# A change to a kernel

A Trainium2 kernel in Tile. Each change is traced through the code before it is run; then its result is given, and at the end why.

## The kernel

This version passes the check below. Parts that the changes do not touch are left out, as marked.

~~~python
import math
from collections import deque
from contextlib import ExitStack, contextmanager
from functools import partial
import numpy as np
import concourse.bass as bass
import concourse.tile as tile
from concourse import mybir
from concourse._compat import with_exitstack
from concourse.masks import make_identity
F32 = mybir.dt.float32
I32 = mybir.dt.int32
# ... lines 13 to 16 left out
P = 128
B, T = 4, 1024
NB = T // P
NT = B * NB
H = 16
# ... lines 22 to 27 stand in the diff
BIG = 1e30
class Core:
    def __init__(self, ctx: ExitStack, tc: tile.TileContext):
        self.tc, self.nc = tc, tc.nc
        nc = tc.nc
        self.const = ctx.enter_context(tc.tile_pool(name="const", bufs=1))
        self.x = self.const.tile([P, NT, P], F32, name="x")
        self.ident = self.const.tile([P, P], F32, name="ident")
        make_identity(nc, self.ident)
        self.ones = self.const.tile([P, P], F32, name="ones")
        nc.gpsimd.memset(self.ones, 1.0)
        self.turn = 0
    @contextmanager
    def psum(self, name, singles, doubles):
        space = bass.MemoryType.PSUM
        with (
            self.tc.tile_pool(name=f"{name}_ps1", bufs=singles, space=space) as self.ps1,
            self.tc.tile_pool(name=f"{name}_ps2", bufs=doubles, space=space) as self.ps2,
        ):
            yield
# ... lines 48 to 51 left out
    def evacuate(self, out, in_):
        self.turn += 1
        if self.turn % 2:
            self.nc.scalar.copy(out, in_)
        else:
            self.nc.vector.tensor_copy(out, in_)
    def transpose(self, dst, srcs, scale=None):
        for i in range(0, len(srcs), 4):
            part = srcs[i : i + 4]
            ps = self.bank()
            for j, src in enumerate(part):
                self.nc.tensor.transpose(ps[:, j * P : (j + 1) * P], src, self.ident)
            n = len(part) * P
            if scale is None:
                self.evacuate(dst[:, i * P : i * P + n], ps[:, :n])
            else:
                self.nc.scalar.activation(dst[:, i * P : i * P + n], ps[:, :n], AF.Copy, scale=scale)
# ... lines 69 to 96 left out
    def normed(self, pool, b, bufs=2):
# ... lines 98 to 102 left out
    def load(self, pool, name, ap, engine=None):
        t = pool.tile(list(ap.shape), F32, tag=name, name=name)
        (engine or self.nc.sync).dma_start(t, ap)
        return t
    def add_to_x(self, t, ps):
        self.nc.vector.tensor_add(self.x[:, t, :], self.x[:, t, :], ps)
def gated_linear_attention(k: Core, wqf_d, wi_d, wo_rep_d, x_d, prepare, after):
    nc, tc = k.nc, k.tc
    scale = DK ** (-0.5)
    with tc.tile_pool(name="gla_w", bufs=1) as wp, tc.tile_pool(name="gla", bufs=2) as pool:
# ... lines 113 to 129 left out
        ready = {}
# ... lines 131 to 170 left out
        def values(b, j):
            v = k.banks()
            for c in range(2):
                nc.tensor.matmul(
                    v[:, c * 512 : (c + 1) * 512],
                    lhsT=wi_rep[:, j, :],
                    rhs=ready[b][0][:, c * 512 : (c + 1) * 512],
                    start=True,
                    stop=True,
                )
            return v
        columns = [(b, j) for b in range(B) for j in range(DK)]
        following = iter(())
        for _ in front(0):
# ... lines 185 to 187 left out
        for n in range(len(columns) + 2):
            if n < len(columns):
                b, j = columns[n]
                _, qT, aT, kT = ready[b]
# ... lines 192 to 198 left out
                if j == 0:
                    ahead = front(b + 1) if b + 1 < B else iter(())
                next(ahead, None)
                if j == DK - 1:
                    next(ahead, None)
                if n + 1 < len(columns):
                    coming = values(*columns[n + 1])
                s = pool.tile([P, T], F32, tag="s", name="s", bufs=4)
                nc.vector.tensor_tensor_scan(s, aT, u, 0.0, ALU.mult, ALU.add)
                nc.gpsimd.tensor_mul(s, qT, s)
                seen[n] = s
                for _ in range(3):
                    next(following, None)
            if n >= 2:
# ... lines 213 to 216 left out
                for t in range(NB):
                    cut = slice(t * P, (t + 1) * P)
                    nc.tensor.matmul(
                        out[b][:, cut], lhsT=s[:, cut], rhs=wo_rep[:, j, :], start=(j == 0 and t % 4 == 0),
                        stop=(j == DK - 1), skip_group_check=True,
                    )
                if j == DK - 1:
                    rows = k.x[:, b * NB : (b + 1) * NB, :].rearrange("p t d -> p (t d)")
                    nc.vector.tensor_add(rows, rows, out.pop(b))
                    for _ in following:
                        pass
                    following = after(pool, b)
# ... lines 229 to 235 stand in the diff
        self.beta = k.load(pool, "beta", beta_d)
        self.wi_d, self.wo_d = wi_d, wo_d
        self.less = pool.tile([P, NE], F32, name="less")
        nc.gpsimd.iota(
            self.less, [[1, NE]], base=-NE, channel_multiplier=0, allow_small_or_imprecise_dtypes=True
        )
        self.spare = pool.tile([P, NT], F32, name="spare")
        nc.gpsimd.iota(
            self.spare, [[P, NT]], base=NSLOT, channel_multiplier=1, allow_small_or_imprecise_dtypes=True
        )
        self.before = pool.tile([P, P], F32, name="before")
        nc.gpsimd.affine_select(
            out=self.before, in_=k.ones, pattern=[[1, P]], compare_op=ALU.is_ge, fill=0.0,
            base=-1, channel_multiplier=-1,
        )
        self.carry = pool.tile([P, NE, NB], F32, name="carry")
# ... lines 252 to 266 stand in the diff
                k.load(pool, f"wi{e}", self.wi_d[e]),
                k.load(pool, f"wo{e}", self.wo_d[e].rearrange("(c p) h -> p c h", p=P)),
            )
            for e in range(NE)
        ]
def dispatch(k: Core, m: Experts, pool, name, b, tags):
    nc = k.nc
# ... lines 274 to 279 stand in the diff
        nc.vector.memset(m.taken, 0.0)
        m.sent.clear()
    mv = tile_of("mv", [P, NB, 2])
    for t in range(NB):
# ... lines 284 to 286 left out
    yield
    var = mv[:, :, 1]
    ve = tile_of("ve", [P, 2, NB])
    r = tile_of("r", [P, 2, NB])
    c = tile_of("c", [P, 2, NB])
# ... lines 292 to 299 left out
    nc.vector.tensor_scalar(c, c, -0.5, 1.5, ALU.mult, ALU.add)
    nc.vector.tensor_mul(r, r, c)
    nc.vector.tensor_mul(r[:, 1], r[:, 1], r[:, 0])
    shift = tile_of("shift", [P, 2, NB])
    for i in range(2):
# ... lines 305 to 322 stand in the diff
    for t in range(NB):
        nc.tensor.matmul(
            lg_ps[:, t * NE : (t + 1) * NE], lhsT=zT[:, t * P : (t + 1) * P], rhs=m.gateT,
            start=True, stop=True,
        )
    lg = tile_of("lg", shape)
    nc.vector.tensor_copy(lg, lg_ps[:, : NB * NE].rearrange("p (t e) -> p t e", e=NE))
    top = tile_of("top")
    nc.vector.tensor_reduce(top, lg, AX.X, ALU.max)
    top_b = top.unsqueeze(2).to_broadcast(shape)
    less_b = m.less.unsqueeze(1).to_broadcast(shape)
    onehot = tile_of("onehot", shape)
    nc.vector.tensor_tensor(onehot, lg, top_b, ALU.is_equal)
    nc.vector.tensor_mul(onehot, onehot, less_b)
    who = tile_of("who")
    nc.vector.tensor_reduce(who, onehot, AX.X, ALU.min)
    nc.vector.tensor_tensor(onehot, less_b, who.unsqueeze(2).to_broadcast(shape), ALU.is_equal)
    nc.vector.tensor_tensor(lg, lg, top_b, ALU.subtract)
    nc.scalar.activation(lg, lg, AF.Exp)
    yield
    flat = onehot.rearrange("p t e -> p (t e)")
    ps = k.bank()
    n = NB * NE
    nc.tensor.matmul(ps[:, :n], lhsT=m.before, rhs=flat, start=True, stop=True)
    nc.tensor.matmul(ps[:, n : 2 * n], lhsT=k.ones, rhs=flat, start=True, stop=True)
# ... lines 348 to 354 stand in the diff
    nc.vector.tensor_sub(counts[:, 0], counts[:, 0], counts[:, 1])
    nc.vector.tensor_add(counts[:, 1, :, 0], counts[:, 1, :, 0], m.taken)
    nc.vector.tensor_tensor_scan(
        ranks.rearrange("p e t -> p (e t)"), m.carry.rearrange("p e t -> p (e t)"),
        counts[:, 1].rearrange("p e t -> p (e t)"), 0.0, ALU.mult, ALU.add,
    )
    nc.vector.tensor_copy(m.taken, ranks[:, :, NB - 1])
    yield
    nc.vector.tensor_add(ranks, ranks, counts[:, 0])
    nc.vector.tensor_mul(ranks, ranks, onehot.rearrange("p t e -> p e t"))
    rank = tile_of("rank")
# ... lines 366 to 372 stand in the diff
    to = tile_of("to")
    nc.vector.tensor_add(to, base, rank)
    nc.vector.tensor_sub(to, to, spare)
    nc.vector.tensor_mul(to, to, keep)
# ... lines 377 to 389 stand in the diff
        )
        k.tc.declare_no_dep(sent.ins, group=f"sent_{name}", reason="rows of their own")
        m.sent.append(sent.ins.name)
# ... lines 393 to 417 stand in the diff
    def inner(e, givenT):
        hps = k.banks()
        for c in range(NI // P):
            nc.tensor.matmul(
                hps[:, c * CAP : (c + 1) * CAP], lhsT=weights[e][0][:, c * P : (c + 1) * P], rhs=givenT,
                start=True, stop=True,
            )
        hid = pool.tile([P, NI // P, CAP], F32, tag="hid", name="hid")
        nc.scalar.activation(hid.rearrange("p c s -> p (c s)"), hps, AF.Gelu)
        return hid
    def outer(e, hid):
        ops = k.bank()
        for a in range(CAP // P):
            for c in range(NI // P):
                nc.tensor.matmul(
# ... lines 433 to 443 stand in the diff
        if e + 2 < NE:
            ready.append(turned(e + 2))
# ... lines 446 to 465 stand in the diff
        self.by_head = near > 1
        self.q = [pool.tile([P, T], F32R, name=f"{name}_q{i}") for i in range(held)]
# ... lines 468 to 476 stand in the diff
            for t in tiles:
                clear = clears.memset(t.bitcast(F32), value)
                for before in behind:
                    k.tc.add_manual_dep(
                        clear.ins, before,
                        mybir.DependencyInfo(mybir.DependencyClass.Sync, mybir.DependencyReason.DATA),
                    )
        with ExitStack() as stack:
            tmp = scratch or stack.enter_context(k.tc.tile_pool(name=f"{name}_set", bufs=1))
            full = tmp.tile([P, 2, P], F32, name="full")
            nc.gpsimd.memset(full, 0.0)
            nc.gpsimd.tensor_copy(full[:, 0, :], k.ident)
            nc.gpsimd.affine_select(
                out=full[:, 1, :], in_=full[:, 1, :], pattern=[[1, P]], compare_op=ALU.is_ge,
                fill=-BIG, base=0, channel_multiplier=-1,
            )
            low = tmp.tile([P, 2, P], F32R, name="low")
            nc.gpsimd.tensor_copy(low, full)
            for g in range(2):
                for a in range(2):
                    loads.dma_start(
# ... lines 498 to 501 left out
        nc.gpsimd.affine_select(
            out=self.mask, in_=self.mask, pattern=[[-1, 512]], compare_op=ALU.is_ge, fill=-BIG,
            base=512 - P, channel_multiplier=1,
        )
    def lay_out(self, b, which, hi, lo):
        rows = self.images[b % 2][which][:, self.at :, :].rearrange("h (d a) t -> h d a t", a=4)
        for a in range(4):
            part = (lo if a >= 2 else hi) if which == 0 else (lo if a % 2 else hi)
            self.k.nc.sync.dma_start(rows[:, :, a, :], part.bitcast(F32))
    def load(self, n):
        b, p = divmod(n, H // 2)
        for which, tiles in ((0, self.q), (1, self.k_)):
            skip = self.at if which or not self.by_head else 0
            for g in range(2):
                self.k.nc.sync.dma_start(
                    tiles[n % self.held].bitcast(F32)[64 * g + skip : 64 * g + self.at + 4 * DK, :],
                    self.images[b % 2][which][2 * p + g, skip:, :],
                )
    def product(self, out, n, g, queries, keys, stationary, last, stop=True):
        rows = slice(64 * g, 64 * g + self.rows + 2 * last)
# ... lines 522 to 525 left out
    def hide(self, ps, g):
        for a in range(2):
            part = self.halves[64 * g : 64 * g + 64, a]
# ... lines 529 to 532 left out
    def maxima(self, n, pool, steps):
        k, nc = self.k, self.k.nc
        nm = pool.tile([P, 2, 2, NB], F32, tag="nm", name="nm", bufs=3)
        for i, c in steps:
            cols = min(512, (i + 1) * P - 512 * c)
            for g in range(2):
# ... lines 539 to 543 left out
                to = nm[:, c, g, i : i + 1]
# ... lines 545 to 590 left out
        for _ in range(min(n, len(later))):
# ... lines 592 to 596 left out
    for _ in range(len(BY_QUERY) * 3):
        next(ahead, None)
    late = None
# ... lines 600 to 632 left out
    for part in late:
# ... lines 634 to 638 left out
def causal_attention(k: Core, pairs: Pairs, wq_d, wk_d, wv_d, wo_d, after):
# ... lines 640 to 642 left out
    with (
        tc.tile_pool(name="ca", bufs=1) as one,
        tc.tile_pool(name="ca_s", bufs=2) as two,
        tc.tile_pool(name="ca_e", bufs=4) as work,
        tc.tile_pool(name="ca_ps", bufs=4, space=space) as k.ps1,
        tc.tile_pool(name="ca_pse", bufs=1, space=space) as ps_e,
        tc.tile_pool(name="ca_pso", bufs=1, space=space) as ps_o,
    ):
# ... lines 651 to 655 left out
        def prologue(b):
            xnT = k.normed(two, b, 1)
            normal[b] = xnT
            for which, w in enumerate((wq, wk)):
                hi = two.tile([P, T], F32R, tag="hi", name="hi", bufs=1)
                lo = two.tile([P, T], F32R, tag="lo", name="lo", bufs=1)
                for c in range(2):
                    cut = slice(c * 512, (c + 1) * 512)
# ... lines 664 to 671 left out
        held = {}
        def values(b, r):
            v = two.tile([P, NB, 4, dv], F32, tag="v", name="v")
            held[b, r] = v
            def piece(t):
                ps = k.bank()
                for i in range(2):
                    nc.tensor.matmul(
                        ps[:, i * 256 : (i + 1) * 256],
                        lhsT=normal[b][:, (t + i) * P : (t + i + 1) * P],
                        rhs=wv[:, r * 256 : (r + 1) * 256],
                        start=True, stop=True,
                    )
                nc.scalar.copy(v[:, t : t + 2].rearrange("p t h d -> p (t h d)"), ps)
            return [partial(piece, t) for t in range(0, NB, 2)]
        def project(b, r, c, ctxt):
            acc = held["acc", c]
# ... lines 689 to 695 left out
        def add(b, c):
            ps = k.bank()
            for t in range(4):
                cut = slice(t * P, (t + 1) * P)
                nc.tensor.transpose(ps[:, cut], held["acc", c][:, cut], k.ident)
            at = b * NB + 4 * c
            rows = k.x[:, at : at + 4, :].rearrange("p t d -> p (t d)")
            nc.vector.tensor_add(rows, rows, ps)
        beside = deque()
        def follow(b):
            pieces = after(two, b)
            beside.extend([lambda: None, *([lambda: next(pieces, None)] * 12)])
        def consume(b, r, c, j, es):
            skip = max(j - 4 * c, 0) * P
            if j == 0:
                held["o"] = [ps_o.tile([P, 512], F32, tag=f"o{i}", name=f"o{i}") for i in range(2)]
                held["e"] = es
                if r == 0:
                    held["acc", c] = two.tile([P, 512], F32, tag=f"acc{c}", name=f"acc{c}", bufs=1)
            outs, v = held["o"], held[b, r]
            total = held["e"]
# ... lines 717 to 719 left out
            def product(which):
                for i in range(4):
                    nc.tensor.matmul(
                        outs[which][32 * i : 32 * i + 32, skip:],
                        lhsT=v[:, j, i, 32 * which : 32 * which + 32],
# ... lines 725 to 727 left out
            def first():
                product(0)
                if end:
                    nc.scalar.copy(raw[:, 0, :], outs[0])
            def second():
                product(1)
                if j:
                    for i in range(2):
                        to = total[i][:, :, skip:]
                        nc.gpsimd.tensor_add(to, to, es[i][:, :, : 512 - skip])
                if c == 0 and j == 0:
                    nb, nr = divmod(b * 4 + r + 1, 4)
                    if nb < B:
                        return values(nb, nr)
                if not end:
                    return
                nc.scalar.copy(raw[:, 1, :], outs[1])
                def sums():
# ... lines 746 to 751 left out
                    nc.scalar.copy(raw[:, 2, :], ps)
                def invert(t):
                    part = raw[:, 2, t * P : (t + 1) * P]
                    nc.vector.reciprocal(part, part)
                ctxt = two.tile([P, 2, 512], F32, tag="ctx", name="ctx")
# ... lines 757 to 760 left out
                todo.append(partial(project, b, r, c, ctxt))
                if r == 3:
                    todo.append(partial(add, b, c))
                    if c:
                        todo.append(partial(follow, b))
                return todo
            return first, second
        softmax_attention(
# ... lines 769 to 795 stand in the diff
        self.wk = k.load(pool, "aa_wk", wk_d)
        self.wv = k.load(pool, "aa_wv", wv_d)
        self.bq = k.load(pool, "aa_bq", bq_d)
        self.bk = k.load(pool, "aa_bk", bk_d)
        self.bv = k.load(pool, "aa_bv", bv_d)
        self.wo = k.load(pool, "aa_wo", wo_d)
        self.bo = k.load(pool, "aa_bo", bo_d)
        self.scale = k.load(pool, "aa_scale", temp_d.partition_broadcast(P))
def alibi_attention(k: Core, pairs: Pairs, weights: AlibiWeights):
    nc, tc = k.nc, k.tc
    space = bass.MemoryType.PSUM
    with (
        tc.tile_pool(name="aa", bufs=1) as one,
        tc.tile_pool(name="aa_s", bufs=2) as two,
        tc.tile_pool(name="aa_e", bufs=4) as work,
        tc.tile_pool(name="aa_ps", bufs=3, space=space) as k.ps1,
        tc.tile_pool(name="aa_pse", bufs=2, space=space) as ps_e,
        tc.tile_pool(name="aa_pso", bufs=1, space=space) as ps_o,
    ):
        wq, wk, wv, wo = weights.wq, weights.wk, weights.wv, weights.wo
        bq, bk, bv, bo, scale = weights.bq, weights.bk, weights.bv, weights.bo, weights.scale
        nc.vector.reciprocal(scale, scale)
        nc.vector.tensor_scalar_mul(scale, scale, 1.0 / math.sqrt(DK))
        ps = k.bank()
        nc.tensor.matmul(ps[:1, :P], lhsT=bv, rhs=wo, start=True, stop=True)
        nc.vector.tensor_add(bo, bo, ps[:1, :P])
        vs = [one.tile([P, NB, H, 32], F32, name=f"v{i}") for i in range(2)]
        def clear(v):
            nc.gpsimd.memset(v[:, :, :, DK:], 0.0)
            nc.gpsimd.memset(v[:, :, :, DK : DK + 1], 1.0)
        def prologue(b):
            xnT = k.normed(two, b, 1)
            for which, (w, bias) in enumerate(((wq, bq), (wk, bk))):
                hi = two.tile([P, T], F32R, tag="hi", name="hi", bufs=1)
                lo = two.tile([P, T], F32R, tag="lo", name="lo", bufs=1)
                for c in range(2):
                    cut = slice(c * 512, (c + 1) * 512)
# ... lines 833 to 855 left out
        held = {}
        def consume(b, r, c, j, es):
            skip = max(j - 4 * c, 0) * P
            end = j == 4 * c + 3
            if j == 0:
                held["o"] = ps_o.tile([P, 512], F32, tag="o", name="o")
                if r == 0:
                    held["ctx", c] = two.tile([P, 4, H, DK], F32, tag="ctx", name="ctx")
# ... lines 864 to 866 left out
            def second():
# ... lines 868 to 877 left out
                def divide():
                    ps = k.bank()
                    for i in range(4):
                        cut = slice(i * P, (i + 1) * P)
                        nc.tensor.transpose(ps[:, cut], o_sb[:, cut], k.ident)
                    got = ps.rearrange("p (t h d) -> p t h d", t=4, d=32)
                    sums = two.tile([P, 4, 4], F32, tag="sums", name="sums")
                    nc.vector.reciprocal(sums, got[:, :, :, DK])
                    nc.vector.tensor_mul(
                        ctxt[:, :, 4 * r : 4 * r + 4, :],
                        got[:, :, :, :DK],
                        sums.unsqueeze(3).to_broadcast([P, 4, 4, DK]),
# ... lines 890 to 893 left out
                def project():
# ... lines 895 to 900 left out
                    rows = k.x[:, at : at + 4, :].rearrange("p t d -> p (t d)")
                    nc.vector.tensor_add(rows, rows, ps)
# ... lines 903 to 905 left out
        softmax_attention(
            k, pairs, work, ps_e, 1.0, partial(pairs.maxima, pool=two, steps=BY_QUERY), prologue, consume,
            False, deque(),
        )
class Rotary:
    def __init__(self, k: Core, pool, wq_d, bq_d, wqs_d, bqs_d, wkkv_d, bkkv_d, wo_d, bo_d, cosT_d, sinT_d, cos_d, sin_d, block_d):
        self.k = k
        self.wq = k.load(pool, "ra_wq", wq_d)
        self.wqs = k.load(pool, "ra_wqs", wqs_d)
        self.wkkv = k.load(pool, "ra_wkkv", wkkv_d)
        self.bq = k.load(pool, "ra_bq", bq_d)
        self.bqs = k.load(pool, "ra_bqs", bqs_d)
# ... lines 918 to 928 stand in the diff
        xn = pool.tile([P, NB, P], F32, tag="ra_xn", name="ra_xn", bufs=1)
        for i in range(0, NB, 4):
            k.layernorm(pool, xn[:, i : i + 4, :], x[:, i : i + 4, :], 4)
            yield
        nc.gpsimd.tensor_add(x, x, self.bo.to_broadcast([P, NB, P]))
        xnT = pool.tile([P, T], F32, tag="ra_xnT", name="ra_xnT", bufs=1)
        k.transpose(xnT, [xn[:, t, :] for t in range(NB)])
        yield
        qT = pool.tile([P, T], F32, tag="ra_qT", name="ra_qT", bufs=1)
        for c in range(2):
            cut = slice(c * 512, (c + 1) * 512)
            ps = k.banks()
            for i, w in enumerate((self.wq, self.wqs)):
                nc.tensor.matmul(
                    ps[:, i * 512 : (i + 1) * 512], lhsT=w, rhs=xnT[:, cut], start=True, stop=True
                )
            other = pool.tile([P, 512], F32, tag="ra_other", name="ra_other", bufs=1)
            nc.vector.scalar_tensor_tensor(
                qT[:, cut], ps[:, :512], self.bq, self.cosT[:, cut], ALU.add, ALU.mult
            )
            nc.vector.scalar_tensor_tensor(
                other, ps[:, 512:], self.bqs, self.sinT[:, cut], ALU.add, ALU.mult
            )
            nc.gpsimd.tensor_add(qT[:, cut], qT[:, cut], other)
            yield
        kk = pool.tile([P, NB, P], F32, tag="ra_kk", name="ra_kk", bufs=1)
        v = pool.tile([P, NB, P], F32, tag="ra_v", name="ra_v", bufs=1)
        for t in range(NB):
# ... lines 957 to 962 left out
            for to, at, table in ((kk[:, t, :], 0, self.cos), (ks, P, self.sin)):
                nc.vector.tensor_mul(
                    to.rearrange("p (h d) -> p h d", d=DK),
                    ps[:, at : at + P].rearrange("p (h d) -> p h d", d=DK),
                    table[:, t, :].unsqueeze(1).to_broadcast([P, H, DK]),
                )
            nc.scalar.copy(v[:, t, :], ps[:, 2 * P : 3 * P])
            nc.gpsimd.tensor_add(kk[:, t, :], kk[:, t, :], ks)
            if t % 4 == 3:
                yield
        ps = k.bank()
# ... lines 974 to 978 left out
        nc.vector.tensor_mul(vk, ps[:, :P], self.block)
        yield
        ps = k.bank()
# ... lines 982 to 984 left out
        yield
        for i in range(0, NB, 4):
# ... lines 987 to 989 left out
                    ps[:, t * P : (t + 1) * P], lhsT=qT[:, (i + t) * P : (i + t + 1) * P], rhs=kvo,
                    start=True, stop=True,
                )
            rows = x[:, i : i + 4, :].rearrange("p t d -> p (t d)")
# ... lines 994 to 1018 stand in the diff
        ps = k.bank()
        nc.tensor.transpose(ps[:1, :P], each, k.ident)
        some = pool.tile([1, 1], F32, name="ff_some", bufs=1)
        nc.vector.tensor_reduce(some, ps[:1, :P], AX.X, ALU.max)
# ... lines 1023 to 1040 stand in the diff
            for name, ap in self.weights_d.items()
        }
def dense_layer(k: Core, f: Dense, name, before=None, out_d=None):
    flag = k.nc.values_load(f.inexact[0:1, 0:1], min_val=0, max_val=1)
    with k.tc.If(flag == 0) as whole:
        dense_parts(k, f, name, True, before, out_d)
    with whole.Else():
        dense_parts(k, f, name, False, before, out_d)
def dense_parts(k: Core, f: Dense, name, exact, before, out_d):
# ... lines 1050 to 1053 left out
    with tc.tile_pool(name=f"ff_{name}{n_parts}", bufs=2) as pool, tc.tile_pool(name=f"ff_{name}{n_parts}w", bufs=1) as wp:
        w = f.short if exact else f.load(k, wp)
        def parts(tag, shape, bufs):
            return [
                pool.tile(shape, kind, tag=f"{tag}{i}", name=f"{tag}{i}", bufs=bufs) for i in range(n_parts)
            ]
        normal = {}
        def norm(b):
            xn = pool.tile([P, NB, P], F32, tag="xn", name="xn", bufs=1)
            for i in range(0, NB, 4):
                k.layernorm(pool, xn[:, i : i + 4, :], k.x[:, b * NB + i : b * NB + i + 4, :], 4)
                yield
            to = parts("xnT", [P, T], 1)
            for i in range(0, NB, 4):
                ps = k.bank()
                for j in range(4):
                    nc.tensor.transpose(ps[:, j * P : (j + 1) * P], xn[:, i + j, :], k.ident)
# ... lines 1071 to 1073 left out
        def split(to, value, pool_does=False):
# ... lines 1075 to 1086 left out
        def lot(n):
# ... lines 1088 to 1092 left out
            cut = slice(half * 512, (half + 1) * 512)
            h = parts("h", [P, nc_h, 512], 3)
            for o in range(nc_h):
# ... lines 1096 to 1104 left out
                to = gate if exact else h[0][:, o, :]
# ... lines 1106 to 1141 left out
            rows = k.x[:, at : at + 4, :]
            nc.vector.tensor_add(
                rows.rearrange("p t d -> p (t d)"), rows.rearrange("p t d -> p (t d)"), ps
            )
            if out_d is not None:
                nc.sync.dma_start(
                    out_d[b, cut, :].rearrange("(t p) d -> p t d", p=P), rows
                )
            yield
        def all_before():
            for b in range(B):
                yield from before(pool, b)
        ahead = all_before() if before else iter(())
        for _ in range(16):
            next(ahead, None)
        lots = [lot(n) for n in range(2 * B)]
        for tick in range(5 * B + 2):
            for lane in range(2):
                n, stage = divmod(tick - 2 * lane, 5)
                if 0 <= n < B:
                    next(lots[2 * n + lane])
                next(ahead, None)
@with_exitstack
def kernel_body(ctx: ExitStack, tc: tile.TileContext, a: dict, out: bass.AP):
    k = Core(ctx, tc)
    dram = ctx.enter_context(tc.tile_pool(name="dram", bufs=1, space=bass.MemoryType.DRAM))
    wp = ctx.enter_context(tc.tile_pool(name="moe_w", bufs=1))
    if True:
# ... lines 1170 to 1183 stand in the diff
            gated_linear_attention(
# ... lines 1185 to 1220 stand in the diff
    "ra_wq", "ra_bq", "ra_wqs", "ra_bqs", "ra_wkkv", "ra_bkkv", "ra_wo", "ra_bo",
    "ra_cosT", "ra_sinT", "ra_cos", "ra_sin", "ra_block",
]
_ALIBI = [
    "aa_wq", "aa_wk", "aa_wv", "aa_bq", "aa_bk", "aa_bv", "aa_wo", "aa_bo", "aa_temp",
]
def _split(v):
    v = np.asarray(v, np.float32)
    hi = ((v.view(np.uint32) + np.uint32(0x800)) & np.uint32(0xFFFFF000)).view(np.float32)
    return hi, (v - hi).astype(np.float32)
def _alibi_rows():
    start = 2.0 ** (-(2.0 ** (-(math.log2(H) - 3))))
    slopes = np.float32([start * start**i for i in range(H)])
    tile_of, place = np.divmod(np.arange(T), P)
    q = np.zeros((H, NEAR, T), np.float32)
    kk = np.zeros((NEAR, T), np.float32)
    steps = P * (np.arange(NB)[:, None] - tile_of[None, :])
    q[:, :NB], q[:, NB : 2 * NB] = _split(slopes[:, None, None] * steps.astype(np.float32))
    kk[:NB] = kk[NB : 2 * NB] = tile_of[None, :] == np.arange(NB)[:, None]
# ... lines 1240 to 1244 left out
def _swapped(w):
    return w.reshape(*w.shape[:-1], -1, 2)[..., ::-1].reshape(w.shape)
def _columns(v):
    return v.reshape(-1, P).T
def _rotary_tables():
    freqs = (1.0 / np.float32(10000.0) ** np.arange(0, DK, 2, dtype=np.float32)).astype(np.float32)
    angles = np.arange(T, dtype=np.float32)[:, None] * freqs[None, :]
    cos = np.repeat(np.cos(angles), 2, axis=1)
    sin = np.repeat(np.sin(angles), 2, axis=1) * np.tile(np.float32([-1.0, 1.0]), DK // 2)
    return np.tile(cos, (1, H)).astype(np.float32), np.tile(sin, (1, H)).astype(np.float32)
def _layout(i):
    cos, sin = _rotary_tables()
    by_tile = lambda t: t.reshape(NB, P, -1).transpose(1, 0, 2)
    block = np.kron(np.eye(H), np.ones((DK, DK))) / math.sqrt(DK)
    wa, ba = i["L1_attn_b_W_attn"], i["L1_attn_b_b_attn"]
    ra = {n: i[f"L1_attn_a_{n}"] for n in ("Wq", "bq", "Wk", "bk", "Wv", "bv", "Wo", "bo")}
    wo = i["L0_attn_a_Wo"].reshape(H, 1, DK, P)
    qrows, krows = _alibi_rows()
# ... lines 1263 to 1286 left out
        "ra_cos": by_tile(cos[:, :DK]),
        "ra_sin": by_tile(sin[:, :DK]),
# ... lines 1289 to 1328 left out
~~~

## The check

Each version is built for the chip and then run in the instruction-level simulator with its race detector on. The run must end, and the outputs must be finite and agree with the reference within bounds. A version can fail by a data race, a semaphore race, a deadlock, NaN or inf, wrong values, a read of memory that it has not written, or a refusal by the build. The simulator fills memory that was never written with NaN and refuses most reads of bytes that still belong to an earlier tile. Tile gives a tile its slot at its first write; tiles of one tag take their slots in the order in which the code first writes them, while other ready work may be reordered; a deadlock over slots is found when the kernel is built.

## Change 1, to the kernel above

~~~diff
--- before.py
+++ after.py
@@ -22,6 +22,7 @@
 DK = P // H
 NE, CAP, NI = 8, 256, 512
 NSLOT = NE * CAP
+ROW = P + 2
 NH = 512
 NEAR = 2 * NB + 4
 EPS = 1e-5
@@ -229,7 +230,7 @@
         for _ in following:
             pass
 class Experts:
-    def __init__(self, k: Core, pool, dram, gateT_d, gamma_d, beta_d, wi_d, wo_d):
+    def __init__(self, k: Core, pool, tmp, dram, gateT_d, gamma_d, beta_d, wi_d, wo_d):
         nc = k.nc
         self.gateT = k.load(pool, "gateT", gateT_d)
         self.gamma = k.load(pool, "gamma", gamma_d)
@@ -252,15 +253,24 @@
         nc.gpsimd.memset(self.carry, 1.0)
         nc.gpsimd.memset(self.carry[:, :, 0:1], 0.0)
         self.taken = pool.tile([P, NE], F32, name="taken")
-        self.weight = pool.tile([P, NT], F32, name="weight")
-        self.slot = pool.tile([P, NT], I32, name="slot")
-        self.slots = dram.tile([NSLOT + NT * P, P], F32, name="slots")
+        self.token = pool.tile([P, NT], I32, name="token")
+        nc.gpsimd.iota(self.token, [[P, NT]], base=0, channel_multiplier=1)
         self.sent = []
-        self.answers = [dram.tile([NSLOT, P], F32, name=f"answers{i}") for i in range(2)]
-        zero = pool.tile([P, P], F32, name="zero")
+        self.slots = [dram.tile([NSLOT + NT * P, ROW], F32, name=f"slots{i}") for i in range(2)]
+        self.back = [dram.tile([NT * P + NSLOT, P], F32, name=f"back{i}") for i in range(2)]
+        blank = tmp.tile([P, NSLOT // P, ROW], F32, name="blank")
+        nc.gpsimd.memset(blank, 0.0)
+        nc.gpsimd.iota(
+            blank.bitcast(I32)[:, :, P], [[P, NSLOT // P]], base=NT * P, channel_multiplier=1
+        )
+        zero = tmp.tile([P, 8, P], F32, name="zero")
         nc.gpsimd.memset(zero, 0.0)
-        for i in range(NSLOT // P):
-            nc.scalar.dma_start(self.slots[i * P : (i + 1) * P, :], zero)
+        for i in range(2):
+            nc.scalar.dma_start(self.slots[i][:NSLOT, :].rearrange("(n p) f -> p n f", p=P), blank)
+            for t in range(0, NT, 8):
+                nc.scalar.dma_start(
+                    self.back[i][t * P : (t + 8) * P, :].rearrange("(n p) f -> p n f", p=P), zero
+                )
     def load(self, k: Core, pool):
         return [
             (
@@ -274,6 +284,7 @@
     cut = slice(b * NB, (b + 1) * NB)
     x = k.x[:, cut, :]
     shape = [P, NB, NE]
+    slots = m.slots[int(name)]
     def tile_of(name, shape=(P, NB), dtype=F32):
         return pool.tile(list(shape), dtype, tag=f"d_{name}", name=f"d_{name}", bufs=1)
     if b == 0:
@@ -305,18 +316,19 @@
         nc.vector.scalar_tensor_tensor(shift[:, i], r[:, i], -1.0, mv[:, :, 0], ALU.mult, ALU.mult)
     nc.vector.tensor_scalar_add(r[:, 0], r[:, 0], 1.0)
     yield
-    z = pool.tile([P, NB, P], F32, tag=tags[0], name="z", bufs=1)
+    z = pool.tile([P, NB, ROW], F32, tag=tags[0], name="z", bufs=1)
+    nc.vector.tensor_copy(z.bitcast(I32)[:, :, P], m.token[:, cut])
     for to, i in ((z, 1), (x, 0)):
         for t in range(NB):
             nc.scalar.activation(
-                to[:, t, :], x[:, t, :], AF.Identity, bias=shift[:, i, t : t + 1], scale=r[:, i, t : t + 1]
+                to[:, t, :P], x[:, t, :], AF.Identity, bias=shift[:, i, t : t + 1], scale=r[:, i, t : t + 1]
             )
         yield
     zT = pool.tile([P, T], F32, tag=tags[1], name="zT", bufs=1)
     for i in range(0, NB, 4):
         ps = k.bank()
         for j in range(4):
-            nc.tensor.transpose(ps[:, j * P : (j + 1) * P], z[:, i + j, :], k.ident)
+            nc.tensor.transpose(ps[:, j * P : (j + 1) * P], z[:, i + j, :P], k.ident)
         nc.scalar.activation(zT[:, i * P : (i + 4) * P], ps, AF.Identity, bias=m.beta, scale=m.gamma)
     yield
     lg_ps = k.bank()
@@ -348,7 +360,7 @@
     by_expert = ps[:, : 2 * n].rearrange("p (i t e) -> p i e t", i=2, e=NE)
     counts = tile_of("counts", [P, 2, NE, NB])
     nc.vector.tensor_copy(counts, by_expert)
-    weight = m.weight[:, cut]
+    weight = tile_of("weight")
     nc.vector.tensor_reduce(weight, lg, AX.X, ALU.add)
     nc.vector.reciprocal(weight, weight)
     ranks = tile_of("ranks", [P, NE, NB])
@@ -366,7 +378,7 @@
     nc.vector.tensor_reduce(rank, ranks.rearrange("p e t -> p t e"), AX.X, ALU.add)
     keep = tile_of("keep")
     nc.vector.tensor_scalar(keep, rank, float(CAP), None, ALU.is_lt)
-    nc.vector.tensor_mul(weight, weight, keep)
+    nc.vector.tensor_mul(z[:, :, P + 1], weight, keep)
     base = tile_of("base")
     nc.vector.tensor_scalar(base, who, float(NE), float(CAP), ALU.add, ALU.mult)
     spare = m.spare[:, cut]
@@ -377,13 +389,10 @@
     nc.vector.tensor_add(to, to, spare)
     to_i = pool.tile([P, NB], I32, tag="d_to_i", name="d_to_i", bufs=2)
     nc.vector.tensor_copy(to_i, to)
-    nc.vector.tensor_mul(rank, rank, keep)
-    nc.vector.tensor_add(base, base, rank)
-    nc.vector.tensor_copy(m.slot[:, cut], base)
     yield
     for t in range(NB):
         sent = nc.gpsimd.indirect_dma_start(
-            out=m.slots,
+            out=slots,
             out_offset=bass.IndirectOffsetOnAxis(ap=to_i[:, t : t + 1], axis=0),
             in_=z[:, t, :],
             in_offset=None,
@@ -393,25 +402,28 @@
         k.tc.add_to_no_dep_group(f"sent_{name}", sent.ins)
         if t % 4 == 3:
             yield
-def experts(k: Core, m: Experts, which, weights, pool, meanwhile=lambda: None):
-    nc, x = k.nc, k.x
-    answers = m.answers[which]
+def experts(k: Core, m: Experts, which, weights, pool, early=lambda: None, late=lambda: None):
+    nc, tc = k.nc, k.tc
+    def behind(load, names):
+        for name in names:
+            tc.add_manual_dep(
+                load.ins, name,
+                mybir.DependencyInfo(mybir.DependencyClass.Sync, mybir.DependencyReason.DATA),
+            )
     given = []
     for e in range(NE):
-        t = pool.tile([P, CAP // P, P], F32, tag="given", name="given", bufs=NE)
+        t = pool.tile([P, CAP // P, ROW], F32, tag="given", name="given", bufs=NE)
         load = nc.sync.dma_start(
-            t, m.slots[e * CAP : (e + 1) * CAP, :].rearrange("(a p) f -> p a f", p=P)
+            t, m.slots[which][e * CAP : (e + 1) * CAP, :].rearrange("(a p) f -> p a f", p=P)
         )
-        for name in m.sent:
-            k.tc.add_manual_dep(
-                load.ins, name,
-                mybir.DependencyInfo(mybir.DependencyClass.Sync, mybir.DependencyReason.DATA),
-            )
+        behind(load, m.sent)
         given.append(t)
+    early()
+    home = []
     def turned(e):
         ps = k.bank()
         for a in range(CAP // P):
-            nc.tensor.transpose(ps[:, a * P : (a + 1) * P], given[e][:, a, :], k.ident)
+            nc.tensor.transpose(ps[:, a * P : (a + 1) * P], given[e][:, a, :P], k.ident)
         givenT = pool.tile([P, CAP], F32, tag="givenT", name="givenT", bufs=3)
         nc.vector.tensor_scalar(givenT, ps[:, :CAP], m.gamma, m.beta, ALU.mult, ALU.add)
         return givenT
@@ -433,11 +445,20 @@
                     ops[:, a * P : (a + 1) * P], lhsT=hid[:, c, a * P : (a + 1) * P],
                     rhs=weights[e][1][:, c, :], start=(c == 0), stop=(c == NI // P - 1),
                 )
-        answer = pool.tile([P, CAP // P, P], F32, tag="answer", name="answer")
-        nc.vector.tensor_copy(answer.rearrange("p a f -> p (a f)"), ops[:, :CAP])
-        nc.sync.dma_start(
-            answers[e * CAP : (e + 1) * CAP, :].rearrange("(a p) f -> p a f", p=P), answer
-        )
+        answer = pool.tile([P, CAP // P, P], F32, tag="answer", name="answer", bufs=4)
+        for a in range(CAP // P):
+            nc.vector.tensor_scalar(
+                answer[:, a, :], ops[:, a * P : (a + 1) * P], given[e][:, a, P + 1 : P + 2], None, ALU.mult
+            )
+            sent = nc.gpsimd.indirect_dma_start(
+                out=m.back[which],
+                out_offset=bass.IndirectOffsetOnAxis(ap=given[e].bitcast(I32)[:, a, P : P + 1], axis=0),
+                in_=answer[:, a, :],
+                in_offset=None,
+            )
+            tc.declare_no_dep(sent.ins, group=f"home{which}", reason="rows of their own")
+            tc.add_to_no_dep_group(f"home{which}", sent.ins)
+            home.append(sent.ins.name)
     ready = [turned(0), turned(1)]
     hid = inner(0, ready.pop(0))
     for e in range(NE):
@@ -446,20 +467,22 @@
         nxt = inner(e + 1, ready.pop(0)) if e + 1 < NE else None
         outer(e, hid)
         hid = nxt
-    meanwhile()
-    for t in range(NT):
-        got = pool.tile([P, P], F32, tag="got", name="got", bufs=4)
-        nc.gpsimd.indirect_dma_start(
-            out=got,
-            out_offset=None,
-            in_=answers,
-            in_offset=bass.IndirectOffsetOnAxis(ap=m.slot[:, t : t + 1], axis=0),
+    for b in range(B):
+        got = pool.tile([P, NB, P], F32, tag="got", name="got", bufs=B)
+        load = nc.sync.dma_start(
+            got, m.back[which][b * T : (b + 1) * T, :].rearrange("(t p) f -> p t f", p=P)
         )
-        nc.vector.scalar_tensor_tensor(
-            x[:, t, :], got, m.weight[:, t : t + 1], x[:, t, :], ALU.mult, ALU.add
-        )
+        behind(load, home)
+        rows = k.x[:, b * NB : (b + 1) * NB, :]
+        nc.vector.tensor_add(rows, rows, got)
+    late()
 class Pairs:
-    def __init__(self, k: Core, pool, dram, name, held, near):
+    @staticmethod
+    def room(dram, name, near):
+        return [
+            [dram.tile([H, near + 4 * DK, T], F32, name=f"{name}_{s}{i}") for s in "qk"] for i in range(2)
+        ]
+    def __init__(self, k: Core, pool, images, name, held, near):
         nc = k.nc
         self.k, self.name, self.at, self.held = k, name, near, held
         self.rows = 62
@@ -468,9 +491,7 @@
         self.k_ = [pool.tile([P, T], F32R, name=f"{name}_k{i}") for i in range(held)]
         self.halves = pool.tile([P, 2, 2, P], F32R, name="halves")
         self.mask = pool.tile([P, 512], F32, name="mask")
-        self.images = [
-            [dram.tile([H, near + 4 * DK, T], F32, name=f"{name}_{s}{i}") for s in "qk"] for i in range(2)
-        ]
+        self.images = images
     def set_up(self, clears, loads, scratch=None, behind=()):
         k, nc, name = self.k, self.k.nc, self.name
         for tiles, value in ((self.q, 0.0), (self.k_, 1.0)):
@@ -769,27 +790,19 @@
             k, pairs, work, ps_e, 1.0 / math.sqrt(DK), partial(pairs.maxima, pool=two, steps=BY_QUERY),
             prologue, consume, True, beside,
         )
-def alibi_rows(k: Core, pairs: Pairs, qrows_d, krows_d):
-    nc, tc = k.nc, k.tc
-    with tc.tile_pool(name="aa_rows", bufs=2) as pool:
-        krows = pool.tile([P, T], F32, tag="rows", name="krows")
-        nc.sync.dma_start(krows[:NEAR, :], krows_d)
-        krows_r = pool.tile([P, T], F32R, tag="rows_r", name="krows_r")
-        nc.vector.tensor_copy(krows_r[:NEAR, :], krows[:NEAR, :])
-        for i, t in enumerate(pairs.k_):
-            for g in range(2):
-                nc.sync.dma_start(
-                    t.bitcast(F32)[64 * g : 64 * g + NEAR, :], krows_r.bitcast(F32)[:NEAR, :]
-                )
-        for h in range(0, H, 4):
-            qrows = pool.tile([P, T], F32, tag="rows", name="qrows")
-            nc.sync.dma_start(qrows[: 4 * NEAR, :], qrows_d[h : h + 4].rearrange("h r t -> (h r) t"))
-            qrows_r = pool.tile([P, T], F32R, tag="rows_r", name="qrows_r")
-            nc.vector.tensor_copy(qrows_r[: 4 * NEAR, :], qrows[: 4 * NEAR, :])
-            for i in range(2):
-                nc.sync.dma_start(
-                    pairs.images[i][0][h : h + 4, :NEAR, :], qrows_r.bitcast(F32)[: 4 * NEAR, :]
-                )
+def alibi_rows(k: Core, pool, qrows_d, krows_d, images, krows_r):
+    parts = [(krows_d, [krows_r])] + [
+        (qrows_d[h : h + 4].rearrange("h r t -> (h r) t"), [i[0][h : h + 4, :NEAR, :] for i in images])
+        for h in range(0, H, 4)
+    ]
+    for of, to in parts:
+        rows = pool.tile([P, T], F32, tag="d_zT", name="rows", bufs=1)[: of.shape[0], :]
+        k.nc.sync.dma_start(rows, of)
+        yield
+        k.nc.vector.tensor_copy(rows.bitcast(F32R), rows)
+        for out in to:
+            k.nc.sync.dma_start(out.bitcast(F32), rows)
+        yield
 class AlibiWeights:
     def __init__(self, k: Core, pool, wq_d, wk_d, wv_d, bq_d, bk_d, bv_d, wo_d, bo_d, temp_d):
         self.wq = k.load(pool, "aa_wq", wq_d)
@@ -918,11 +931,11 @@
         self.bkkv = k.load(pool, "ra_bkkv", bkkv_d)
         self.wo = k.load(pool, "ra_wo", wo_d)
         self.bo = k.load(pool, "ra_bo", bo_d.partition_broadcast(P))
-        self.cosT = k.load(pool, "ra_cosT", cosT_d, k.nc.scalar)
-        self.sinT = k.load(pool, "ra_sinT", sinT_d, k.nc.scalar)
-        self.cos = k.load(pool, "ra_cos", cos_d, k.nc.scalar)
-        self.sin = k.load(pool, "ra_sin", sin_d, k.nc.scalar)
-        self.block = k.load(pool, "ra_block", block_d, k.nc.scalar)
+        self.cosT = k.load(pool, "ra_cosT", cosT_d)
+        self.sinT = k.load(pool, "ra_sinT", sinT_d)
+        self.cos = k.load(pool, "ra_cos", cos_d)
+        self.sin = k.load(pool, "ra_sin", sin_d)
+        self.block = k.load(pool, "ra_block", block_d)
     def pieces(self, pool, b):
         k, nc = self.k, self.k.nc
         x = k.x[:, b * NB : (b + 1) * NB, :]
@@ -994,25 +1007,29 @@
             nc.vector.tensor_add(rows, rows, ps)
         yield
 class Dense:
-    def __init__(self, k: Core, weights_d):
+    def __init__(self, k: Core, dram, weights_d):
         self.inexact = k.const.tile([1, 1], I32, name="inexact")
         self.weights_d = dict(zip(("w1", "w2", "h1", "h2", "w3"), weights_d))
+        self.short_d = {
+            name: dram.tile(list(ap.shape), F32R, name=f"ff_{name}r") for name, ap in self.weights_d.items()
+        }
     def look(self, k: Core, pool):
         nc = k.nc
         found = pool.tile([P, 16], F32, name="ff_found", bufs=1)
         nc.gpsimd.memset(found, 0.0)
-        parts = [ap.rearrange("(c p) o -> c p o", p=P)[c] for ap in self.weights_d.values()
-                 for c in range(ap.shape[0] // P)]
-        for i, part in enumerate(parts):
+        parts = [
+            (ap[c * P : (c + 1) * P, :], self.short_d[name][c * P : (c + 1) * P, :])
+            for name, ap in self.weights_d.items() for c in range(ap.shape[0] // P)
+        ]
+        for i, (part, part_r) in enumerate(parts):
             n = part.shape[1]
             w = pool.tile([P, 512], F32, tag="ff_look", name="ff_look")
             nc.sync.dma_start(w[:, :n], part)
             short = pool.tile([P, 512], F32R, tag="ff_short", name="ff_short")
             nc.scalar.copy(short[:, :n], w[:, :n])
+            nc.sync.dma_start(part_r.bitcast(F32), short.bitcast(F32)[:, :n])
             nc.gpsimd.tensor_sub(w[:, :n], w[:, :n], short.bitcast(F32)[:, :n])
-            nc.scalar.activation(
-                short.bitcast(F32)[:, :n], w[:, :n], AF.Abs, accum_out=found[:, i : i + 1]
-            )
+            nc.scalar.activation(w[:, :n], w[:, :n], AF.Abs, accum_out=found[:, i : i + 1])
             yield
         each = pool.tile([P, 1], F32, name="ff_each", bufs=1)
         nc.vector.tensor_reduce(each, found, AX.X, ALU.max)
@@ -1023,18 +1040,17 @@
         nc.vector.tensor_scalar(some, some, 0.0, None, ALU.is_gt)
         nc.vector.tensor_copy(self.inexact, some)
         yield
-    def ready(self, k: Core, pool, loads, s1_d, s2_d, t1_d, t2_d, s3_d):
+    def ready(self, k: Core, pool, s1_d, s2_d, t1_d, t2_d, s3_d):
+        self.short = {}
+        for name, ap in self.short_d.items():
+            view = ap.rearrange("(c p) o -> p c o", p=P)
+            self.short[name] = pool.tile(list(view.shape), F32R, name=f"ff_{name}s")
+            k.nc.sync.dma_start(self.short[name].bitcast(F32), view.bitcast(F32))
         self.s1 = k.load(pool, "ff_s1", s1_d)
         self.s2 = k.load(pool, "ff_s2", s2_d)
         self.t1 = k.load(pool, "ff_t1", t1_d)
         self.t2 = k.load(pool, "ff_t2", t2_d)
         self.s3 = k.load(pool, "ff_s3", s3_d)
-        self.short = {}
-        for name, w in self.load(k, loads).items():
-            short = pool.tile(list(w.shape), F32R, name=f"ff_{name}s")
-            self.short[name] = short
-            for c in range(w.shape[1]):
-                k.nc.scalar.copy(short[:, c, :], w[:, c, :])
     def load(self, k: Core, pool):
         return {
             name: k.load(pool, f"ff_{name}", ap.rearrange("(c p) o -> p c o", p=P))
@@ -1170,14 +1186,20 @@
         m, weights = [], []
         first = ExitStack()
         side = first.enter_context(tc.tile_pool(name="moe0_w", bufs=1, side="right"))
-        f = Dense(k, [a[n] for n in _DENSE])
+        f = Dense(k, dram, [a[n] for n in _DENSE])
         def beside_gla(pool, b):
             yield from dispatch(k, m[0], pool, "0", b, ("d_z", "d_zT"))
             if b == 0:
                 yield from f.look(k, pool)
+        images = Pairs.room(dram, "aa", NEAR)
+        krows_r = dram.tile([NEAR, T], F32R, name="krows_r")
+        def beside_causal(pool, b):
+            yield from dispatch(k, m[0], pool, "1", b, ("d_z", "d_zT"))
+            if b == 0:
+                yield from alibi_rows(k, pool, a["aa_qrows"], a["aa_krows"], images, krows_r)
         def prepare():
             m.append(
-                Experts(k, wp, dram, a["gateT"], a["gamma"], a["beta"], a["moe_wi"], a["moe_wo"])
+                Experts(k, wp, side, dram, a["gateT"], a["gamma"], a["beta"], a["moe_wi"], a["moe_wo"])
             )
             weights.append(m[0].load(k, side))
         with k.psum("first", 2, 3):
@@ -1185,36 +1207,44 @@
                 k, a["gla_wqf"], a["gla_wi"], a["gla_wo"], a["x"], prepare, beside_gla,
             )
         with tc.tile_pool(name="ca_pairs", bufs=1) as rows:
-            pairs = Pairs(k, rows, dram, "ca", 6, 1)
+            pairs = Pairs(k, rows, Pairs.room(dram, "ca", 1), "ca", 6, 1)
             pairs.set_up(k.nc.gpsimd, k.nc.scalar, rows)
             with k.psum("moe0", 4, 2), tc.tile_pool(name="moe0", bufs=2) as pool:
                 experts(k, m[0], 0, weights[0], pool)
             first.close()
             causal_attention(
                 k, pairs, a["ca_wq"], a["ca_wk"], a["ca_wv"], a["ca_wo"],
-                lambda pool, b: dispatch(k, m[0], pool, "1", b, ("d_z", "d_zT")),
+                beside_causal,
             )
         rows = ctx.enter_context(tc.tile_pool(name="aa_pairs", bufs=1, side="right"))
-        pairs = Pairs(k, rows, dram, "aa", 6, NEAR)
+        pairs = Pairs(k, rows, images, "aa", 6, NEAR)
         aa = []
+        ff_w = ctx.enter_context(tc.tile_pool(name="ff_w", bufs=1, side="right"))
+        third = ExitStack()
+        ra_w = third.enter_context(tc.tile_pool(name="ra_w", bufs=1, side="right"))
+        rotary = []
+        def next_layers():
+            rotary.append(Rotary(k, ra_w, *(a[n] for n in _ROTARY)))
+            f.ready(k, ff_w, *(a[n] for n in _SCALES))
         def last_attention():
             pairs.set_up(k.nc.vector, k.nc.sync, behind=m[0].sent[-1:])
-            alibi_rows(k, pairs, a["aa_qrows"], a["aa_krows"])
+            for t in pairs.k_:
+                for g in range(2):
+                    k.nc.sync.dma_start(
+                        t.bitcast(F32)[64 * g : 64 * g + NEAR, :], krows_r.bitcast(F32)
+                    )
             aa.append(AlibiWeights(k, rows, *(a[n] for n in _ALIBI)))
         with (
             k.psum("moe1", 4, 2), tc.tile_pool(name="moe1", bufs=2) as pool,
             tc.tile_pool(name="moe1_w", bufs=1) as side,
         ):
-            experts(k, m[0], 1, m[0].load(k, side), pool, last_attention)
-        with tc.tile_pool(name="ff_w", bufs=1) as wp:
-            with tc.tile_pool(name="ff_load", bufs=1) as loads:
-                f.ready(k, wp, loads, *(a[n] for n in _SCALES))
-            with k.psum("third", 4, 2), tc.tile_pool(name="ra", bufs=1) as pool:
-                rotary = Rotary(k, pool, *(a[n] for n in _ROTARY))
-                dense_layer(k, f, "0", rotary.pieces)
-            alibi_attention(k, pairs, aa[0])
-            with k.psum("fourth", 4, 2):
-                dense_layer(k, f, "1", None, out)
+            experts(k, m[0], 1, m[0].load(k, side), pool, next_layers, last_attention)
+        with k.psum("third", 4, 2):
+            dense_layer(k, f, "0", rotary[0].pieces)
+        third.close()
+        alibi_attention(k, pairs, aa[0])
+        with k.psum("fourth", 4, 2):
+            dense_layer(k, f, "1", None, out)
 _DENSE = ["ff_w1", "ff_w2", "ff_h1", "ff_h2", "ff_w3"]
 _SCALES = ["ff_s1", "ff_s2", "ff_t1", "ff_t2", "ff_s3"]
 _ROTARY = [
~~~

### Trace

1. The hunks in order.
 - `ROW = 130` is new. `Experts` gains `tmp`, `token`, two `slots` tiles of [2048+4096, 130], two `back` tiles of [4096+2048, 128], and `blank` and `zero` in `tmp`.
 - `dispatch` widens `z` (tag `d_z`) to 130 columns: column 128 is the token and column 129 the weight. It scatters to `m.slots[int(name)]`.
 - `experts` loads 130-column rows, scales each answer, scatters it to `back[which]`, and reads back per batch.
 - `Pairs` takes its `images` from outside, through `room`.
 - `alibi_rows` becomes a generator with tag `d_zT`, writing `images` and `krows_r`.
 - `Rotary` loads on the default queue.
 - `Dense` stores rounded weights to `short_d`, and `ready` loads them.
 - `tile_hybrid_kernel` runs `alibi_rows` beside causal attention, and moves the rotary and dense pools.

2. Does the token column hold an index of the right type? `nc.vector.tensor_copy(z.bitcast(I32)[:, :, P], m.token[:, cut])` copies int32 to int32. VectorE converts integers through fp32, exact below 2^24 by the Trainium skill's VectorE page. Tokens are at most 4095 and blanks at most 4096+2047 = 6143, and `back` has 6144 rows. The bounds hold.

3. Is every byte of a `z` row written before the scatter? Columns 0..127 come from the `Identity` activation, 128 from the token copy, and 129 from `tensor_mul(z[:, :, P + 1], weight, keep)`, which precedes the `yield` before the sends. The transposes read only `:P`. All 130 columns are written.

4. Do unused expert slots read garbage? `blank` covers 16 chunks of 128 rows, so 2048 rows, in both `slots` tiles. Its features and weight are zero and its token is 4096+slot. An overflow token goes to a spare row at 2048 or above, which no expert loads. For e=7 the load covers rows 1792..2047. This is covered by the blank.

5. Is `back` written where `got` reads? The reads cover rows 0..4095. `for t in range(0, NT, 8)` with NT=32 gives t=0, 8, 16, 24, each 1024 rows of zeros from a [128, 8, 128] tile. Kept tokens overwrite their own row. The load waits on every name in `home` through `behind(load, home)`. Two scatters never name one row, as tokens are unique and blanks have rows of their own. No race appears here.

6. Are the operands in `experts` legal? `tensor_scalar` on VectorE reads PSUM `ops` and a [128,1] SBUF scalar and writes SBUF. The scatter is issued from GpSimd out of SBUF, reading the index from `given[e]`, which has `bufs=NE`, so all eight stay live. `got` has B=4 slots for four batches. No slot cycle shows.

7. `Dense.look` writes `short` by a ScalarE copy, stores it, subtracts on GpSimd, then takes `Abs` in place on `w`. The stored value is no longer overwritten by `Abs`. The 16 accumulator columns are unchanged. `ready` reads `short_d` after `look`, which runs under `beside_gla`, where the consumer drains with `for _ in following: pass`. That generator is finished by full exhaustion, at least for each earlier batch when the next begins and in the last loop printed after it.

8. Pool order: on the right side `moe0_w` closes at `first.close()`, then `aa_pairs`, `ff_w`, `ra_w` open, and `third.close()` removes the last. The stack order is respected. The space total cannot be formed from the printed lines, since dense weight shapes are left out.

9. `alibi_rows` now has five parts: krows, then h=0, 4, 8, 12. Each part has two `yield`s, so 10 resumptions are needed to issue all of its stores. Each part's store is issued only by the second resumption of that part. Does the consumer resume it often enough?

10. The consumer in causal attention is `follow`: `beside.extend([lambda: None, *([lambda: next(pieces, None)] * 12)])`. It gives 12 resumptions per batch and no draining loop over `pieces`. The diff does not touch it. The deque holds callables, so whoever empties it performs exactly 12 `next` calls for b=0.

11. Yields of `dispatch`, as printed: one after the `mv` loop, one after `tensor_scalar_add(r[:, 0]...)`, two in the `(z, x)` loop, one after `zT`, one after `Exp`, one after `m.taken`, one before the sends, two in the send loop at t=3 and t=7. That is 10; any yield in left-out lines would only raise it. Previously 12 calls sufficed: 10 yields, the eleventh ending the generator.

12. With `beside_causal` for b=0: calls 1 to 10 stop at the dispatch yields. Call 11 ends dispatch and enters `alibi_rows`, issues the krows load and yields. Call 12 issues the F32R copy and the store to `krows_r`, and yields. There is no call 13. The parts h=0, 4, 8, 12 are never traced, so `images[i][0][h:h+4, :NEAR, :]` receives no store. For b=1..3 the generator is dispatch alone, so nothing makes it up.

13. Does any other line write those rows? `lay_out` writes `self.images[b % 2][which][:, self.at :, :]` with `at = NEAR = 2*8+4 = 20`, so rows 20..51 only. `Pairs.room` merely allocates. `last_attention` copies `krows_r` into the `k_` tiles and touches no image. The old store from the removed `alibi_rows` is gone. Rows 0..19 of all 16 heads stay unwritten in both q images.

14. Are they read? `Pairs.load` sets `skip = self.at if which or not self.by_head else 0`. Here `by_head = near > 1` is true, so for which=0 skip is 0, and the DMA reads `self.images[b % 2][0][2 * p + g, 0:, :]`, rows 0..51. At n=0 this brings 20 unwritten rows of 1024 fp32 values for heads 0 and 1 into the `q` tiles, and `product` contracts over them. Memory never written holds NaN in the simulator.

15. Forecast: slots, tokens and read-back close. The one fault is certain on every schedule, because the instructions never exist: the first alibi query load reads image rows nobody wrote. The direct fault is that read of unwritten DRAM. Failing on the unwritten read is likelier than being named for the NaN, though the two are close.

Verdict before the run: it reads memory that it has not written, or goes out of bounds (chance of passing: 5 in 100).

### Result

The version produced NaN or inf.

~~~text
NonfiniteError: aa_q0_80 has 20480 nan elements, 38.46153846153847%
~~~

## Trying a fix

Steps 12 to 14 found it. The name `aa_q0` fits `images[0][0]`; 20480 = 20 × 1024 NaN out of 52 × 1024 read is 38.46%, rows 0..19 of one head. The repair must supply the ten missing resumptions for b=0, best in `follow`, which counts them.

~~~diff
--- before.py
+++ after.py
@@ -726,5 +726,5 @@
         def follow(b):
             pieces = after(two, b)
-            beside.extend([lambda: None, *([lambda: next(pieces, None)] * 12)])
+            beside.extend([lambda: None, *([lambda: next(pieces, None)] * (12 if b else 22))])
         def consume(b, r, c, j, es):
             skip = max(j - 4 * c, 0) * P
~~~

Twelve calls were enough for `dispatch`, left-out yields included, and the five parts add ten yields, so 22 calls issue every store. The single deque keeps `d_zT` uses sequential. The risk is how left-out lines empty the longer deque for b=0, and a second fault in ALiBi attention or the last dense layer that the NaN hid. The first failure came late, after a complete build, so a pass is likely. Chance of passing: 85 in 100.

The patched version passed the check.

The pass confirms that the patch cures the fault: at 22 calls the q-row stores are issued, and no part of the change is given up. It was not run on a chip. "the ten missing resumptions" is wrong: by the printed yields the last store needs call 20, so eight were missing and ten were added. Draining `pieces` in `follow` was another place.

## Why change 1 failed

The deciding rule, that unwritten memory holds NaN, comes from the check's text; the call count comes from the code. Before the change `alibi_rows` was a plain function that `last_attention` called, so its loops issued every store however often `beside` was advanced.

On a chip (not run) the stores are equally absent, so the q rows would hold leftover DRAM bytes and the position bias would be wrong: real harm.

The trace in hindsight. The cause was reached exactly, but the result was named for the NaN and not for the unwritten read that the forecast put first. Steps 9 to 14 decided it: 20 calls to the last store by the printed yields, 12 given, and `skip` 0 at the reader.

Step 15 is false in "Failing on the unwritten read is likelier than being named for the NaN": the checker reported NaN elements.

Step 11 rested on left-out `dispatch` lines for further yields, and said so; the NaN rows fit its count. Step 10 rested on unseen code that empties `beside`. Step 14's contraction over those rows rests on left-out `product` lines. The pass of the patched version supports steps 2 to 7 in the simulator only.

To carry over. When work is appended to a generator that a caller advances a fixed number of times, count the yields up to the last store against that number, and look for a drain such as `for _ in following: pass`; `follow` has none.
